# A change to a kernel

A Trainium2 kernel in raw Bass. Each change is traced through the code before it is run; then its result is given, and at the end why.

## The reference

~~~python
import numpy as np
import jax
import jax.numpy as jnp
def _softmax(x, axis=-1):
    return jax.nn.softmax(x, axis=axis)
def _gelu(x):
    return jax.nn.gelu(x, approximate=True)
def _silu(x):
    return jax.nn.silu(x)
def _sigmoid(x):
    return jax.nn.sigmoid(x)
def _layernorm(x, axis=-1, eps=1e-05):
    m = jnp.mean(x, axis=axis, keepdims=True)
    v = jnp.var(x, axis=axis, keepdims=True)
    return (x - m) / jnp.sqrt(v + eps)
def _scatter_add(tgt, idx, src, axis=0):
    return tgt.at[idx].add(src)
def _segment_sum(src, seg, n):
    return jax.ops.segment_sum(src, seg, n)
kernel_name = 'mk_adj_preln_d1_adj_r2_eeea70'
def setup_inputs(seed: int=0):
    np.random.seed(seed)
    _w = jnp.asarray
    def _rec_inputs():
        import jax
        import jax.numpy as jnp
        _gk = jax.random.key(seed)
        x = -0.0005207 + 1.001 * jax.random.normal(jax.random.fold_in(_gk, 1), (4096, 128), jnp.float32)
        _a = jax.random.bernoulli(jax.random.fold_in(_gk, 2), 0.00195312, (4096, 4096))
        adj = _a.astype(jnp.int32)
        return (x, adj)
    x, adj = _rec_inputs()
    def _L0_gnn_setup():
        import jax, jax.numpy as jnp
        import numpy as np
        ALPHA = 0.2
        MASK_VAL = -9000000000000000.0
        key = jax.random.key(seed)
        k1, k2, k3, k4 = jax.random.split(key, 4)
        N, Fin, Fout = (4096, 128, 128)
        h = jax.random.normal(k1, (N, Fin), dtype=jnp.float32)
        adj = jax.random.randint(k2, (N, N), 0, 2, dtype=jnp.int32)
        W = jax.random.normal(k3, (Fin, Fout), dtype=jnp.float32) * 0.06
        a = jax.random.normal(k4, (2 * Fout, 1), dtype=jnp.float32) * 0.06
        return {'h': h, 'adj': adj, 'W': W, 'a': a}
    _L0_gnn_all = _L0_gnn_setup()
    _L0_gnn_in = {k: v for k, v in _L0_gnn_all.items() if k in ('W', 'a')}
    del _L0_gnn_all
    return {'x': x, 'adj': adj, 'L0_gnn_W': _L0_gnn_in['W'], 'L0_gnn_a': _L0_gnn_in['a']}
def reference(x, adj, L0_gnn_W, L0_gnn_a):
    import jax
    import jax.numpy as jnp
    def _L0_gnn_ref(h, adj, W, a):
        import jax, jax.numpy as jnp
        import numpy as np
        ALPHA = 0.2
        MASK_VAL = -9000000000000000.0
        Fout = W.shape[1]
        Wh = h @ W
        a1, a2 = (a[:Fout, 0], a[Fout:, 0])
        e = (Wh @ a1)[:, None] + (Wh @ a2)[None, :]
        e = jnp.where(e > 0, e, ALPHA * e)
        e = jnp.where(adj > 0, e, MASK_VAL)
        attention = jax.nn.softmax(e, axis=1)
        h_prime = attention @ Wh
        return jax.nn.elu(h_prime)
    h = jnp.maximum(_layernorm(x, axis=-1), 0.0)
    x = x + _L0_gnn_ref(h, adj, L0_gnn_W, L0_gnn_a)
    return x
_drawn_inputs = setup_inputs
def setup_inputs(seed=0):
    import zlib
    import numpy as np
    out = dict(_drawn_inputs(seed))
    spreads = {}
    factors = {}
    for name, (base, spread) in spreads.items():
        noise = np.random.default_rng([zlib.crc32(name.encode()), seed]).standard_normal(out[name].shape)
        drawn = base * np.exp(spread * noise) if base else spread * noise
        out[name] = jnp.asarray(drawn.astype(out[name].dtype))
    for name, factor in factors.items():
        out[name] = (out[name] * factor).astype(out[name].dtype)
    return out
~~~

## The kernel

This version passes the check below. Parts that the changes do not touch are left out, as marked.

~~~python
from contextlib import ExitStack
import math
import concourse.bass as bass
from concourse import mybir
ALU = mybir.AluOpType
ACT = mybir.ActivationFunctionType
AX = mybir.AxisListType
F32 = mybir.dt.float32
F16 = mybir.dt.float16
BF16 = mybir.dt.bfloat16
I32 = mybir.dt.int32
U32 = mybir.dt.uint32
U8 = mybir.dt.uint8
P = 128
BT = 4
BLOCK = BT * P
CT = 2 * BT
CHUNK = CT * P
EPS = 1e-5
ALPHA = 0.2
B = 1.0 - ALPHA
LOG_WEIGHT = 7.5 * math.log(2.0)
LOG_VALUE = 10.0 * math.log(2.0)
SEED = 2.0 ** -50
WEIGHT_RANGE = (0.6, 60000.0)
VALUE_SQUARES = 60000.0 ** 2
VALUE_RMS = 4.0
MASKED = 9e15
RING = 4
QUARTER = 32
WORDS = 4
PT = 3
def bass_graph_attention(nc: bass.Bass, x: bass.AP, adj: bass.AP, w: bass.AP, a: bass.AP, out: bass.AP):
    N, F = x.shape
    T = N // P
    NB = N // BLOCK
    G = NB // 2
    C = N // CHUNK
    U = NB
    SETS = C - 2
    ORDER = [[*range(U)] if c < SETS else [0, 1, 4, 2, 5, 3, 6, 7] for c in range(C)]
    LOADS = [(c, u, None) for c in range(SETS) for u in range(U)]
    for c in range(SETS, C):
        LOADS += [(c, 0, None), (c, None, 0), (c, None, 1), (c, 1, None), (c, None, 2), (c, None, 3), (c, 2, None), (c, 3, None)]
    FILLED = [len([b for b in range(a % RING, a + 1, RING) if (LOADS[b][1] is None) == (LOADS[a][1] is None)]) for a in range(C * U)]
    V = F + 1
    W2 = F + 2
    VP = 160
    LO, HI = 0, 1
    BANKS = ((0, 3), (3, 6), (6, 8))
    assert F == P and w.shape == (F, F) and N == 4096
    x_v = x.rearrange("(b p q) f -> b p q f", p=P, q=BT)
    out_v = out.rearrange("(c b p q) f -> c p b q f", b=2, p=P, q=BT)
    adj_v = adj.rearrange("(c b p q) (u j) -> c b u p q j", b=2, p=P, q=BT, j=BLOCK)
    adj_lin = adj.rearrange("(c p t) (u j) -> c u p t j", p=P, t=CT, j=BLOCK)
    x_lin = x.rearrange("(c p t) f -> c p (t f)", p=P, t=CT)
    out_lin = out.rearrange("(c p t) f -> c p (t f)", p=P, t=CT)
    adj_set = adj.rearrange("(c h r t) (s k j) -> c s h k r t j", h=4, r=QUARTER, t=CT, k=4, j=BLOCK)
    adj_rows_v = adj.rearrange("(b p q) j -> b p q j", p=P, q=BT)
    out_rows_v = out.rearrange("(b p q) f -> b p q f", p=P, q=BT)
    with ExitStack() as ctx:
        def sb(name, shape, dt):
            return ctx.enter_context(nc.sbuf_tensor(name, shape, dt))
        def ps(name, shape, dt):
            return ctx.enter_context(nc.psum_tensor(name, shape, dt))
        def sem(name):
            return ctx.enter_context(nc.semaphore(name))
        first = sb("first", [P, 5 * CHUNK], F32)
        x_sb = first[:, 0:T * F].rearrange("p (t f) -> p t f", f=F)
        hn = first[:, T * F:5 * CHUNK].rearrange("p (b q f) -> p b q f", b=2, q=BT)
        moved = first[:, 2 * CHUNK:2 * CHUNK + T // 2 * VP]
        val_set = moved.bitcast(F16).rearrange("p (t e v) -> p t e v", t=T // 2, e=2)
        word_set = moved.rearrange("p (t e v) -> p t e v", t=T // 2, e=2)
        raw = sb("raw", [P, RING, CT, BLOCK], I32)
        mask = sb("mask", [P, RING, CT, BLOCK], U8)
        words = sb("words", [P, WORDS, CHUNK], F32)
        g_row = sb("g_row", [P, N], F32)
        val = sb("val", [P, T, 2, VP], F16)
        val_f32 = val[:].rearrange("p t e v -> p (t e v)").bitcast(F32)
        val_word = val_f32.rearrange("p (t e v) -> p t e v", t=T, e=2)
        wh_sb = sb("wh_sb", [P, T, W2], F32)
        second = sb("second", [P, 4 * CHUNK], F32)
        h_t = second[:, 0:2 * CHUNK].rearrange("p (b i) -> p b i", b=4)
        v32 = second[:, 2 * CHUNK:4 * CHUNK].rearrange("p (g t f) -> p g t f", g=2, t=CT)
        num = sb("num", [P, CT, V], F32)
        hp = sb("hp", [P, CT, F], F32)
        neg = sb("neg", [P, CT, F], F32)
        pos = v32[:, 0]
        w_sb = sb("w_sb", [P, W2], F32)
        wa_t = sb("wa_t", [P, W2], F32)
        a_sb = sb("a_sb", [2, F], F32)
        ident = sb("ident", [P, P], F32)
        ident_b = sb("ident_b", [P, P], BF16)
        log_weight = sb("log_weight", [P, 1], F32)
        log_value = sb("log_value", [P, 1], F32)
        step_bias = sb("step_bias", [P, 1], F32)
        warm = sb("warm", [P, 1], F32)
        stats = sb("stats", [P, T, 6], F32)
        twice = sb("twice", [P, T], F32)
        apart = sb("apart", [P, T], F32)
        spread_sq = sb("spread_sq", [P, T], F32)
        var4 = sb("var4", [P, T], F32)
        half_rstd = sb("half_rstd", [P, T], F32)
        minus_half = sb("minus_half", [P, CT], F32)
        gq = sb("gq", [P, 2, T], F32)
        gq_hi = sb("gq_hi", [P, 2, T], F32)
        gq_word = sb("gq_word", [P, 2, T], F32)
        dv = sb("dv", [P, T], F32)
        seed_row = sb("seed_row", [P, V], F32)
        rz = sb("rz", [P, CT], F32)
        ones = sb("ones", [P, 1], F32)
        squares = sb("squares", [P, G], F32)
        in_range = sb("in_range", [P, 2 * T + G], F32)
        above_low = sb("above_low", [P, 2 * T], F32)
        check = sb("check", [P, 2], F32)
        outside = sb("outside", [1, 2], F32)
        general = sb("general", [1, 1], I32)
        slot = [raw[:, s].rearrange("p t j -> p (t j)") for s in range(RING)]
        adj_rows = slot[1]
        score = slot[2].bitcast(F32)
        keep = slot[3].bitcast(F32)
        weights_t = keep.rearrange("p (t i) -> p t i", i=P)
        f2_row = g_row[:]
        row_max = sb("row_max", [P, 2], F32)
        row_sum = sb("row_sum", [P, 2], F32)
        x_tile, res_tile, hp_tile, pos_tile, neg_tile = hn[:, 0, 0], hn[:, 0, 1], hn[:, 0, 2], hn[:, 0, 3], hn[:, 1, 0]
        acc = ps("acc", [P, 4, 512], F32)
        mask_t = ps("mask_t", [P, 2, 2, 512], F32)
        aux = acc[:, 3, :]
        words_h = words[:].bitcast(F16).rearrange("p s (i e) -> p s i e", e=2)
        gq_word_h = gq_word[:].bitcast(F16).rearrange("p u (t e) -> p u t e", e=2)
        mask_pairs = mask[:].bitcast(BF16).rearrange("p s t (j h) -> p s t j h", h=2)
        maskt_pairs = mask_t[:].bitcast(BF16)
        maskt_quads = mask_t[:].rearrange("p s h x -> p s (h x)").bitcast(U32)
        maskt_fourths = mask_t[:].rearrange("p s h x -> p s (h x)").bitcast(U8).rearrange("p s (i e) -> p s e i", e=4)
        pairs = [second[:, 0:2 * CHUNK], second[:, 2 * CHUNK:4 * CHUNK], mask[:, 2:4].rearrange("p s t j -> p (s t j)").bitcast(F32)]
        pair_bytes = [b.bitcast(U8).rearrange("p (m h t x) -> p m h t x", m=2, h=4, t=CT) for b in pairs]
        pair_quads = [b.bitcast(U32).rearrange("p (m h t j) -> p m t h j", m=2, h=4, t=CT) for b in pairs]
        PAIRS = {SETS: (0, 1), SETS + 1: (2, 0)}
        maskt_bytes = mask_t[:].bitcast(U8).rearrange("p s h (i e) -> p s h i e", e=2)
        def acc_tile(t):
            return acc[:, t // PT, (t % PT) * V:(t % PT + 1) * V]
        def acc_bank(k):
            t0, t1 = BANKS[k]
            return acc[:, k, 0:(t1 - t0) * V].rearrange("p (t v) -> p t v", v=V)
        def projected(bank, n):
            return bank[:, 0:n * W2].rearrange("p (t f) -> p t f", f=W2)
        def group(g):
            return slice(g * CT, (g + 1) * CT)
        def turned_bank(b):
            return mask_t[:, 1, b % 2, :]
        def rows_of(c):
            if c < SETS:
                return x_sb[:, group(c)]
            t0 = T * VP // 2 + (c - SETS) * CHUNK
            return val_f32[:, t0:t0 + CHUNK].rearrange("p (t f) -> p t f", f=F)
        def is_set(c, u):
            return c >= SETS and u >= 4
        def turning(c, u):
            if c < SETS:
                return c * U + u + 1, c * U + u + 1 - RING
            i = SETS * U + (c - SETS) * 4 + u
            return i + 1, i + 1 - (RING if i < SETS * U + 2 else 2)
        def mask_slot(c, u):
            return u % RING if c < SETS else u % 2
        x_in = [sem(f"x_in{b}") for b in range(NB)]
        w_in = sem("w_in")
        raw_in = [[sem(f"raw_in{s}_{k}") for k in range(2)] for s in range(RING)]
        set_in = [sem(f"set_in{i}") for i in range(RING)]
        set_turned = sem("set_turned")
        pad_clear = sem("pad_clear")
        pad_ready = sem("pad_ready")
        val_moved = sem("val_moved")
        rows_in = [sem(f"rows_in{c}") for c in range(C)]
        seeded = sem("seeded")
        first_bytes = sem("first_bytes")
        act_bytes = sem("act_bytes")
        turned = sem("turned")
        words_ready = sem("words_ready")
        words_free = sem("words_free")
        acc_done = sem("acc_done")
        acc_free = sem("acc_free")
        ident_ready = sem("ident_ready")
        consts = sem("consts")
        warm_ready = sem("warm_ready")
        dve_chain = sem("dve_chain")
        mean_in = sem("mean_in")
        var_ready = sem("var_ready")
        rstd_ready = sem("rstd_ready")
        hn_dve = sem("hn_dve")
        hn_act = sem("hn_act")
        hn_pool = sem("hn_pool")
        wt_ps = sem("wt_ps")
        wt_ready = sem("wt_ready")
        wa_ps = sem("wa_ps")
        wa_ready = sem("wa_ready")
        ht_ps = sem("ht_ps")
        ht_ready = sem("ht_ready")
        wh_ps = sem("wh_ps")
        wh_ready = sem("wh_ready")
        exps_ready = sem("exps_ready")
        word_ready = sem("word_ready")
        v32_first = sem("v32_first")
        v32_ready = sem("v32_ready")
        vh_ready = sem("vh_ready")
        vl_first = sem("vl_first")
        vl_ready = sem("vl_ready")
        z_ready = sem("z_ready")
        spread_ps = sem("spread_ps")
        grow_ready = sem("grow_ready")
        wh_sum = sem("wh_sum")
        mean_ps = sem("mean_ps")
        mean_ready = sem("mean_ready")
        rz_ready = sem("rz_ready")
        hp_ready = sem("hp_ready")
        neg_ready = sem("neg_ready")
        pos_ready = sem("pos_ready")
        ex_ready = sem("ex_ready")
        sum_ready = sem("sum_ready")
        res_ready = sem("res_ready")
        less_one = sem("less_one")
        last_rz = sem("last_rz")
        last_pos = sem("last_pos")
        last_ex = sem("last_ex")
        last_res = sem("last_res")
        out_done = sem("out_done")
        squares_ready = sem("squares_ready")
        check_ready = sem("check_ready")
        check_ps = sem("check_ps")
        act_done = sem("act_done")
        pool_done = sem("pool_done")
        general_ready = sem("general_ready")
        gen_spread = sem("gen_spread")
        gen_row = sem("gen_row")
        gen_in = sem("gen_in")
        gen_step = sem("gen_step")
        gen_max = sem("gen_max")
        gen_exp = sem("gen_exp")
        gen_turned = sem("gen_turned")
        gen_copied = sem("gen_copied")
        gen_prod = sem("gen_prod")
        gen_neg = sem("gen_neg")
        gen_elu = sem("gen_elu")
        gen_res = sem("gen_res")
        gen_out = sem("gen_out")
        GEN_STEPS = 10
        OUT_DMAS = C - 1 + 3
        SP_QUARTERS, ACT_QUARTERS = (0, 1), (2, 3)
        MOVES = 4 * 4
        block = ctx.enter_context(nc.Block())
        def wait_bank(engine, c, k):
            if k < 2:
                engine.wait_ge(acc_done, 2 * c + k + 1)
            else:
                engine.wait_ge(words_free, U * BT * (c + 1))
        @block.sync
        def _(sp):
            def load_x(b):
                sp.dma_start(x_sb[:, b * BT:(b + 1) * BT, :], x_v[b]).then_inc(x_in[b], 16)
            def load_raw(at, k):
                c, u, _ = LOADS[at]
                rows = adj_v[c, k, u] if c < SETS else adj_lin[c, u][:, k * BT:(k + 1) * BT]
                sp.dma_start(raw[:, at % RING, k * BT:(k + 1) * BT], rows).then_inc(raw_in[at % RING][k], 16)
            def load_set(at):
                c, _, h = LOADS[at]
                for k in SP_QUARTERS:
                    sp.dma_start(raw[k * QUARTER:(k + 1) * QUARTER, at % RING], adj_set[c, 1, h, k]).then_inc(set_in[at % RING], 16)
            def move_values(k):
                for m in range(4):
                    sp.dma_start(val_set[k * QUARTER:(k + 1) * QUARTER, 4 * m:4 * m + 4],
                                 val[m * QUARTER:(m + 1) * QUARTER, (4 + k) * BT:(5 + k) * BT]).then_inc(val_moved, 16)
            def load_rows(c):
                sp.dma_start(rows_of(c).rearrange("p t f -> p (t f)"), x_lin[c]).then_inc(rows_in[c], 16)
            for b in range(4):
                load_x(b)
            load_raw(0, 0)
            for b in range(4, 6):
                load_x(b)
            load_raw(0, 1)
            for b in range(6, NB):
                load_x(b)
            for at in range(1, C * U):
                if LOADS[at][1] is None:
                    sp.wait_ge(act_bytes, 2 * (at - RING) + 1)
                    load_set(at)
                else:
                    for k in range(2):
                        if (at, k) == (RING, 0):
                            sp.wait_ge(first_bytes, 1)
                        elif at >= RING:
                            sp.wait_ge(act_bytes, 2 * (at - RING) + (1 if LOADS[at - RING][1] is None else k))
                        load_raw(at, k)
                if 18 <= at < 22:
                    if at == 18:
                        sp.wait_ge(vl_ready, G - 1)
                        sp.wait_ge(pad_ready, 2)
                        sp.wait_ge(ht_ps, NB)
                    move_values(at - 18)
                if at == 26:
                    sp.wait_ge(words_free, SETS * U * BT)
                    sp.wait_ge(val_moved, MOVES * 16)
                    load_rows(C - 2)
                    load_rows(C - 1)
            last = out_lin[C - 1].rearrange("p (t f) -> p t f", f=F)
            for k, (t0, t1) in enumerate(BANKS):
                sp.wait_ge(last_res, k + 1)
                sp.dma_start(last[:, t0:t1], rows_of(C - 1)[:, t0:t1]).then_inc(out_done, 16)
            sp.wait_ge(general_ready, 1)
            with sp.If(sp.value_load(general[0:1, 0:1], min_val=0, max_val=1) > 0):
                sp.wait_ge(out_done, 16 * OUT_DMAS)
                with sp.Fori(0, NB) as b:
                    with sp.Fori(0, BT) as q:
                        sp.wait_ge(gen_res, b * BT + q + 1)
                        sp.nop(nofuse=True)
                        sp.dma_start(adj_rows, adj_rows_v[bass.ds(b, 1), :, bass.ds(q, 1)].rearrange("g p q j -> (g p q) j")
                                     ).then_inc(gen_in, 16)
                        sp.dma_start(x_tile, x_v[bass.ds(b, 1), :, bass.ds(q, 1)].rearrange("g p q f -> (g p q) f")
                                     ).then_inc(gen_in, 16)
                        sp.wait_ge(gen_res, b * BT + q + 2)
                        sp.nop(nofuse=True)
                        sp.dma_start(out_rows_v[bass.ds(b, 1), :, bass.ds(q, 1)].rearrange("g p q f -> (g p q) f"), res_tile
                                     ).then_inc(gen_out, 16)
                        sp.wait_ge(gen_out, (b * BT + q + 1) * 16)
                        sp.nop(nofuse=True)
            sp.wait_ge(out_done, 16 * OUT_DMAS)
        @block.gpsimd
        def _(pool):
            nc.gpsimd.memset(ident[:], 0.0).then_inc(ident_ready, 1)
            pool.wait_ge(ident_ready, 1)
            nc.gpsimd.affine_select(out=ident[:], in_=ident[:], compare_op=ALU.not_equal, fill=1.0, base=0,
                                    pattern=[[-1, P]], channel_multiplier=1).then_inc(ident_ready, 1)
            pool.wait_ge(ident_ready, 2)
            nc.gpsimd.tensor_copy(ident_b[:], ident[:]).then_inc(ident_ready, 1)
            nc.gpsimd.memset(ones[:], 1.0)
            nc.gpsimd.memset(seed_row[:], SEED).then_inc(consts, 1)
            nc.gpsimd.memset(val_word[:, :, :, V // 2:VP // 2], 0.0).then_inc(pad_clear, 1)
            pool.sem_inc(hp_ready, 1)
            def inverse_deviation(i, t0, t1):
                pool.wait_ge(var_ready, i + 1)
                nc.gpsimd.tensor_tensor(half_rstd[:, t0:t1], var4[:, t0:t1], minus_half[:, 0:t1 - t0], ALU.pow).then_inc(rstd_ready, 1)
            def centre(b):
                pool.wait_ge(mean_in, b // 2 + 2)
                pool.wait_ge(ht_ps, b - 1)
                for q in range(2, BT):
                    t = b * BT + q
                    last = nc.gpsimd.tensor_scalar(hn[:, b % 2, q], x_sb[:, t], -2.0, twice[:, t:t + 1], ALU.mult, ALU.add)
                last.then_inc(hn_pool, 1)
            def weigh(g):
                pool.wait_ge(z_ready, 2)
                if g == 2:
                    pool.wait_ge(vl_first, 2)
                if g == 3:
                    pool.wait_ge(vl_ready, 1)
                nc.gpsimd.tensor_tensor(v32[:, g % 2], wh_sb[:, group(g), 0:F],
                                        dv[:, group(g)].unsqueeze(2).broadcast_to([P, CT, F]), ALU.mult).then_inc(v32_ready, 1)
                pool.wait_ge(vh_ready, g + 2)
                nc.gpsimd.tensor_tensor(val[:, group(g), 1, 0:F], v32[:, g % 2], val[:, group(g), 0, 0:F], ALU.subtract
                                        ).then_inc(vl_ready, 1)
            inverse_deviation(0, 0, BT)
            inverse_deviation(1, BT, CT)
            for g in range(1, G):
                centre(2 * g)
                centre(2 * g + 1)
                inverse_deviation(g + 1, g * CT, (g + 1) * CT)
            for g in range(1, G):
                weigh(g)
            pool.wait_ge(vl_ready, G - 1)
            total = v32[:, 0]
            nc.gpsimd.tensor_tensor(total, wh_sb[:, group(0), 0:F], wh_sb[:, group(1), 0:F], ALU.add).then_inc(wh_sum, 1)
            for g in range(2, G):
                pool.wait_ge(wh_sum, g - 1)
                nc.gpsimd.tensor_tensor(total, total, wh_sb[:, group(g), 0:F], ALU.add).then_inc(wh_sum, 1)
            for i, n in enumerate((4, 2, 1)):
                pool.wait_ge(wh_sum, G - 1 + i)
                nc.gpsimd.tensor_tensor(total[:, 0:n], total[:, 0:n], total[:, n:2 * n], ALU.add).then_inc(wh_sum, 1)
            def tail(c):
                if c >= 1:
                    pool.wait_ge(acc_free, 3 * c + 3)
                    nc.gpsimd.tensor_tensor(num[:], num[:], seed_row[:].unsqueeze(1).broadcast_to([P, CT, V]), ALU.add).then_inc(seeded, 1)
                pool.wait_ge(rz_ready, c + 1)
                nc.gpsimd.tensor_tensor(hp[:], num[:, :, 0:F], rz[:].unsqueeze(2).broadcast_to([P, CT, F]), ALU.mult
                                        ).then_inc(hp_ready, 1)
                pool.wait_ge(neg_ready, c + 1)
                nc.gpsimd.tensor_scalar(hp[:], hp[:], 0.0, -1.0, ALU.max, ALU.add).then_inc(pos_ready, 1)
                pool.wait_ge(pos_ready, c + 1)
                if c >= SETS:
                    pool.wait_ge(rows_in[c], 16)
                nc.gpsimd.tensor_tensor(hp[:], hp[:], rows_of(c), ALU.add).then_inc(sum_ready, 1)
                pool.wait_ge(sum_ready, c + 1)
                pool.wait_ge(ex_ready, c + 1)
                nc.gpsimd.tensor_tensor(rows_of(c), hp[:], neg[:], ALU.add).then_inc(res_ready, 1)
                pool.wait_ge(res_ready, c + 1)
            pool.wait_ge(squares_ready, G)
            for c in range(C - 1):
                tail(c)
            pool.wait_ge(rows_in[C - 1], 16)
            nc.gpsimd.tensor_scalar(hp[:], rows_of(C - 1), -1.0, None, ALU.add).then_inc(less_one, 1)
            pool.drain().then_inc(pool_done, 1)
        @block.scalar
        def _(act):
            act.dma_start(w_sb[:, 0:F], w).then_inc(w_in, 16)
            act.dma_start(a_sb[:], a.rearrange("(k o) e -> k (o e)", k=2)).then_inc(w_in, 16)
            act.wait_ge(consts, 6)
            nc.scalar.activation(warm[:], warm[:], ACT.Exp).then_inc(warm_ready, 1)
            def centre(b):
                act.wait_ge(mean_in, b + 1 if b < 2 else b // 2 + 2)
                if b >= 2:
                    act.wait_ge(ht_ps, b - 1)
                for q in range(2) if b >= 2 else range(2, BT):
                    t = b * BT + q
                    last = nc.scalar.activation(hn[:, b % 2, q], x_sb[:, t], ACT.Identity, scale=-2.0, bias=twice[:, t:t + 1])
                last.then_inc(hn_act, 1)
            def rectify(b):
                act.wait_ge(ht_ps, b + 1)
                if b >= 4:
                    act.wait_ge(wh_ps, 3 * (b // 2 - 2) + 3)
                nc.scalar.activation(h_t[:, b % 4], turned_bank(b), ACT.Relu, scale=-1.0).then_inc(ht_ready, 1)
            def exponentials(g0, g1):
                act.wait_ge(wh_ready, 3 * g1)
                tt = slice(g0 * CT, g1 * CT)
                f1, f2 = (wh_sb[:, tt, F + u] for u in range(2))
                for row, f, scale, bias in ((gq[:, 0, tt], f1, -B, log_weight), (gq[:, 1, tt], f2, B, log_weight),
                                            (dv[:, tt], f2, ALPHA, log_value)):
                    nc.scalar.activation(row, f, ACT.Exp, scale=scale, bias=bias[:, 0:1]).then_inc(exps_ready, 1)
            def high_values(g, t0, t1):
                if g == 0:
                    act.wait_ge(v32_first, t1 // BT)
                else:
                    act.wait_ge(v32_ready, g)
                nc.scalar.copy(val[:, g * CT + t0:g * CT + t1, 0, 0:F], v32[:, g % 2, t0:t1]).then_inc(vh_ready, 1)
            def to_bytes(c, u, k):
                at = LOADS.index((c, u, None))
                act.wait_ge(raw_in[at % RING][k], FILLED[at] * 16)
                if (c, u) >= (0, RING):
                    act.wait_ge(turned, turning(c, u)[1])
                nc.scalar.activation(mask[:, mask_slot(c, u), k * BT:(k + 1) * BT], raw[:, at % RING, k * BT:(k + 1) * BT], ACT.Sign,
                                     scale=1.0, bias=step_bias[:, 0:1]).then_inc(act_bytes, 1)
            def set_to_bytes(c, h):
                at = LOADS.index((c, None, h))
                act.wait_ge(set_in[at % RING], 64 * FILLED[at])
                for k in range(2):
                    if c == SETS:
                        act.wait_ge(mean_ps, 1)
                        act.wait_ge(wh_ps, 3 * G)
                    elif k == 0:
                        act.wait_ge(turned, SETS * U)
                    else:
                        act.wait_ge(set_turned, 2)
                    nc.scalar.activation(pair_bytes[PAIRS[c][k]][:, :, h],
                                         raw[:, at % RING, :, k * 256:(k + 1) * 256].rearrange("p t (m x) -> p m t x", m=2), ACT.Sign,
                                         scale=1.0, bias=step_bias[:, 0:1]).then_inc(act_bytes, 1)
            def load_set(at):
                if at < C * U and LOADS[at][1] is None:
                    c, _, h = LOADS[at]
                    act.wait_ge(act_bytes, 2 * (at - RING) + 1)
                    for k in ACT_QUARTERS:
                        act.dma_start(raw[k * QUARTER:(k + 1) * QUARTER, at % RING], adj_set[c, 1, h, k]).then_inc(set_in[at % RING], 16)
            def row_copy(g, k):
                act.wait_ge(spread_ps, 2 * g + k + 1)
                if g < SETS:
                    nc.scalar.copy(g_row[:, g * CHUNK + k * 512:g * CHUNK + (k + 1) * 512], mask_t[:, 0, k, :] if g == 0 else aux
                                   ).then_inc(grow_ready, 1)
                else:
                    nc.scalar.copy(g_row[:, g * CHUNK:(g + 1) * CHUNK].rearrange("p (l q k h) -> p k l q h", l=2, q=BT, k=2)[:, k],
                                   aux.rearrange("p (q h l) -> p l q h", q=BT, l=2)).then_inc(grow_ready, 1)
            def take_sums(c):
                if c >= 2:
                    act.wait_ge(hp_ready, c + 1)
                for k, (t0, t1) in enumerate(BANKS):
                    wait_bank(act, c, k)
                    nc.scalar.copy(num[:, t0:t1], acc_bank(k)).then_inc(acc_free, 1)
            def square(g):
                if g >= 1:
                    act.wait_ge(squares_ready, g)
                nc.scalar.activation(neg[:], val[:, group(g), 0, 0:F], ACT.Square, accum_out=squares[:, g:g + 1]
                                     ).then_inc(squares_ready, 1)
            centre(0)
            centre(1)
            act.wait_ge(wt_ps, 1)
            nc.scalar.copy(wa_t[:], aux[:, 0:W2]).then_inc(wt_ready, 1)
            rectify(0)
            act.wait_ge(wa_ps, 1)
            nc.scalar.copy(w_sb[:, F:W2], aux[:, F:W2]).then_inc(wa_ready, 1)
            rectify(1)
            centre(2)
            centre(3)
            exponentials(0, 1)
            rectify(2)
            rectify(3)
            row_copy(0, 0)
            row_copy(0, 1)
            high_values(0, 0, BT)
            to_bytes(0, 0, 1)
            centre(4)
            centre(5)
            rectify(4)
            rectify(5)
            high_values(0, BT, CT)
            centre(6)
            centre(7)
            to_bytes(0, 1, 0)
            rectify(6)
# ... lines 503 to 520 left out
            def tail(c):
                act.wait_ge(hp_ready, c + 2)
                nc.scalar.activation(neg[:], hp[:], ACT.Relu, scale=-1.0).then_inc(neg_ready, 1)
                act.wait_ge(neg_ready, c + 1)
                nc.scalar.activation(neg[:], neg[:], ACT.Exp, scale=-1.0).then_inc(ex_ready, 1)
            def store(c):
                act.wait_ge(res_ready, c + 1)
                if c < SETS:
                    act.dma_start(out_v[c].rearrange("p b q f -> p b (q f)"),
                                  rows_of(c).rearrange("p (b q) f -> p b (q f)", b=2)).then_inc(out_done, 16)
                else:
                    act.dma_start(out_lin[c], rows_of(c).rearrange("p t f -> p (t f)")).then_inc(out_done, 16)
            for at in range(U, C * U):
                c, u, h = LOADS[at]
                if u is None:
                    set_to_bytes(c, h)
                else:
                    for k in range(2):
                        to_bytes(c, u, k)
# ... lines 540 to 578 left out
        def _(dve):
            links = [0]
            def link(ins):
                links[0] += 1
                ins.then_inc(dve_chain, 1)
                dve.wait_ge(dve_chain, links[0])
# ... lines 585 to 589 left out
            def row_halves(b):
                dve.wait_ge(x_in[b], 16)
                for t in range(b * BT, (b + 1) * BT):
                    last = nc.vector.bn_stats(stats[:, t, :], x_sb[:, t, :])
                return last
            def moments(i, t0, t1):
                tt = slice(t0, t1)
                nc.vector.tensor_tensor(twice[:, tt], stats[:, tt, 1], stats[:, tt, 4], ALU.add).then_inc(mean_in, 1)
                link(nc.vector.tensor_tensor(apart[:, tt], stats[:, tt, 1], stats[:, tt, 4], ALU.subtract))
                nc.vector.scalar_tensor_tensor(spread_sq[:, tt], stats[:, tt, 2], F * EPS, stats[:, tt, 5], ALU.add, ALU.add)
                link(nc.vector.tensor_tensor(apart[:, tt], apart[:, tt], apart[:, tt], ALU.mult))
                nc.vector.scalar_tensor_tensor(var4[:, tt], spread_sq[:, tt], 4.0 / F, apart[:, tt], ALU.mult, ALU.add
                                               ).then_inc(var_ready, 1)
            def centre(b):
                dve.wait_ge(mean_in, b + 1)
                for q in range(2):
                    t = b * BT + q
                    last = nc.vector.tensor_scalar(hn[:, b % 2, q], x_sb[:, t], -2.0, twice[:, t:t + 1], ALU.mult, ALU.add)
                last.then_inc(hn_dve, 1)
            def keep_projected(g, k):
                t0, t1 = BANKS[k]
                tt = slice(g * CT + t0, g * CT + t1)
                dve.wait_ge(wh_ps, 3 * g + k + 1)
                dve.wait_ge(rstd_ready, g + 2 if g else 1 + (t1 > BT))
                nc.vector.tensor_tensor(wh_sb[:, tt], projected(acc[:, k, :], t1 - t0),
                                        half_rstd[:, tt].unsqueeze(2).broadcast_to([P, t1 - t0, W2]), ALU.mult).then_inc(wh_ready, 1)
            def make_words(g0, g1, exps):
                tt = slice(g0 * CT, g1 * CT)
                dve.wait_ge(exps_ready, exps - 1)
                link(nc.vector.tensor_scalar(gq_hi[:, :, tt].bitcast(U32), gq[:, :, tt].bitcast(U32), 0xFFFFE000, None,
                                             ALU.bitwise_and))
                nc.vector.tensor_copy(gq_word_h[:, :, tt, HI], gq_hi[:, :, tt]).then_inc(word_ready, 1)
                nc.vector.tensor_tensor(gq_word_h[:, :, tt, LO], gq[:, :, tt], gq_hi[:, :, tt], ALU.subtract).then_inc(word_ready, 1)
            def split_weights_sums(g0, g1, exps):
                tt = slice(g0 * CT, g1 * CT)
                dve.wait_ge(exps_ready, exps)
                dve.wait_ge(pad_clear, 1)
                link(nc.vector.tensor_copy(val[:, tt, 0, F], dv[:, tt]))
                nc.vector.tensor_tensor(val[:, tt, 1, F], dv[:, tt], val[:, tt, 0, F], ALU.subtract).then_inc(z_ready, 1)
                dve.wait_ge(word_ready, 4 if g0 else 2)
                nc.vector.tensor_copy(val_word[:, tt, 0, V // 2 + 1], gq_word[:, 1, tt]).then_inc(pad_ready, 1)
            def first_values(k):
                tt = slice(k * BT, (k + 1) * BT)
                dve.wait_ge(exps_ready, 3)
                nc.vector.tensor_tensor(v32[:, 0, tt], wh_sb[:, tt, 0:F], dv[:, tt].unsqueeze(2).broadcast_to([P, BT, F]), ALU.mult
                                        ).then_inc(v32_first, 1)
            def first_low_values(k):
                tt = slice(k * BT, (k + 1) * BT)
                dve.wait_ge(vh_ready, k + 1)
                nc.vector.tensor_tensor(val[:, tt, 1, 0:F], v32[:, 0, tt], val[:, tt, 0, 0:F], ALU.subtract).then_inc(vl_first, 1)
            def turn_set(c, i):
                m = ORDER[c][i] - 4
                if m == 0:
                    dve.wait_ge(act_bytes, 2 * LOADS.index((c, None, 3)) + 1)
                dve.wait_ge(words_ready, 4 * (c * U + i - 1))
                nc.vector.transpose(maskt_quads[:, i % 2].rearrange("p (t h r) -> p t h r", h=4, r=QUARTER),
                                    pair_quads[PAIRS[c][m // 2]][:, m % 2]).then_inc(set_turned, 1)
            def weights(c, i, q):
                n, u = c * U + i, ORDER[c][i]
                if q == 0:
                    if is_set(c, u):
                        dve.wait_ge(set_turned, (c - SETS) * 4 + u - 4 + 1)
                        dve.wait_ge(val_moved, MOVES * 16)
                    else:
                        dve.wait_ge(turned, turning(c, u)[0])
                if n >= 1:
                    dve.wait_ge(words_free, 4 * n + q - WORDS + 1)
                t = u * BT + q
                if is_set(c, u):
                    word, bytes_t = word_set[:, t - T // 2, 0, V // 2 + 1:V // 2 + 2], maskt_fourths[:, i % 2, q]
                else:
                    word, bytes_t = gq_word[:, 1, t:t + 1], maskt_bytes[:, i % 2, q // 2, :, q % 2]
                nc.vector.scalar_tensor_tensor(words[:, q], g_row[:, c * CHUNK:(c + 1) * CHUNK], word, bytes_t, ALU.max, ALU.mult
                                               ).then_inc(words_ready, 1)
            def take_sums(c):
                dve.wait_ge(hp_ready, c + 1)
                for k, (t0, t1) in enumerate(BANKS):
                    wait_bank(dve, c, k)
                    nc.vector.tensor_tensor(num[:, t0:t1], acc_bank(k), seed_row[:].unsqueeze(1).broadcast_to([P, t1 - t0, V]), ALU.add
                                            ).then_inc(acc_free, 1)
                dve.wait_ge(acc_free, 3 * c + 3)
                invert(c)
            def invert(c):
                if c >= 1:
                    dve.wait_ge(seeded, c)
                nc.vector.reciprocal(rz[:], num[:, :, F]).then_inc(rz_ready, 1)
# ... lines 676 to 684 left out
            dve.wait_ge(raw_in[0][0], 16)
            nc.vector.tensor_scalar(mask[:, 0, 0:BT], raw[:, 0, 0:BT], 0, None, ALU.is_gt).then_inc(first_bytes, 1)
            make_words(0, 1, 3)
            first_values(0)
# ... lines 689 to 709 left out
            for u in range(1, U):
                for q in range(BT):
# ... lines 712 to 715 left out
                    if (u, q) == (7, 2):
                        dve.wait_ge(mean_ps, 1)
                        dve.wait_ge(consts, 6)
                        nc.vector.tensor_scalar(seed_row[:, 0:F], aux[:, 0:F], SEED / N, None, ALU.mult).then_inc(mean_ready, 1)
                    weights(0, u, q)
            dve.wait_ge(mean_ready, 1)
            for c in range(1, C):
                dve.wait_ge(grow_ready, 2 * c + 2)
                for u in range(U):
                    for q in range(BT):
                        if q == BT - 1 and u < U - 1 and is_set(c, ORDER[c][u + 1]):
                            turn_set(c, u + 1)
                        weights(c, u, q)
# ... lines 729 to 733 left out
            W = 2 * T
            gq_all = gq[:].rearrange("p u t -> p (u t)")
            link(nc.vector.tensor_scalar(above_low[:], gq_all, WEIGHT_RANGE[0], None, ALU.is_ge))
            nc.vector.scalar_tensor_tensor(in_range[:, 0:W], gq_all, WEIGHT_RANGE[1], above_low[:], ALU.is_le, ALU.mult)
            link(nc.vector.tensor_scalar(in_range[:, W:W + G], squares[:], VALUE_SQUARES, None, ALU.is_le))
            nc.vector.tensor_reduce(check[:, 0:1], in_range[:], AX.X, ALU.add)
            nc.vector.tensor_reduce(check[:, 1:2], squares[:], AX.X, ALU.add).then_inc(check_ready, 1)
            def last_result(k):
                t0, t1 = BANKS[k]
                dve.wait_ge(last_ex, k + 1)
                nc.vector.scalar_tensor_tensor(rows_of(C - 1)[:, t0:t1], neg[:, t0:t1], 1.0, hp[:, t0:t1], ALU.min, ALU.add
                                               ).then_inc(last_res, 1)
# ... lines 746 to 760 left out
            dve.wait_ge(check_ps, 1)
            nc.vector.tensor_scalar(outside[:, 0:1], aux[0:1, 0:1], P * (W + G) - 0.5, None, ALU.is_lt)
            link(nc.vector.tensor_scalar(outside[:, 1:2], aux[0:1, 1:2], N * F * VALUE_RMS ** 2, None, ALU.is_lt))
            link(nc.vector.tensor_tensor(general[:], outside[:, 0:1], outside[:, 1:2], ALU.max))
            dve.wait_ge(act_done, 1)
            dve.wait_ge(pool_done, 1)
            dve.drain().then_inc(general_ready, 1)
            with dve.If(dve.value_load(general[0:1, 0:1], min_val=0, max_val=1) > 0):
# ... lines 769 to 771 left out
                with dve.Fori(0, T) as t:
                    step = [0]
                    def then(ins):
                        step[0] += 1
                        ins.then_inc(gen_step, 1)
                        dve.wait_ge(gen_step, t * GEN_STEPS + step[0])
                    dve.wait_ge(gen_in, (t + 1) * 32)
                    nc.vector.tensor_scalar(keep.rearrange("p (b q j) -> p b q j", b=NB, q=BT),
                                            adj_rows.rearrange("p (b j q) -> p b q j", b=NB, q=BT), 0, None, ALU.is_gt)
                    then(nc.vector.tensor_scalar(score, f2_row, wh_sb[:, bass.ds(t, 1), F:F + 1].rearrange("p t f -> p (t f)"), None,
                                                 ALU.add))
                    then(nc.vector.scalar_tensor_tensor(score, score, ALPHA, score, ALU.mult, ALU.max))
# ... lines 784 to 786 left out
                    then(nc.vector.tensor_reduce(row_max[:, 0:1], score, AX.X, ALU.max))
                    nc.vector.tensor_scalar(row_max[:, 1:2], row_max[:, 0:1], -1.0, None, ALU.mult).then_inc(gen_max, 1)
                    for half in range(2):
                        dve.wait_ge(gen_turned, 2 * t + half + 1)
# ... lines 791 to 794 left out
                    dve.wait_ge(gen_prod, t + 1)
                    then(nc.vector.tensor_scalar(hp_tile, mask_t[:, 1, 1, 0:F], row_sum[:, 1:2], None, ALU.mult))
                    nc.vector.tensor_scalar(neg_tile, hp_tile, 0.0, None, ALU.min).then_inc(gen_neg, 1)
                    then(nc.vector.tensor_scalar(pos_tile, hp_tile, 0.0, None, ALU.max))
                    then(nc.vector.tensor_tensor(pos_tile, pos_tile, x_tile, ALU.add))
                    dve.wait_ge(gen_elu, t + 1)
# ... lines 801 to 803 left out
        def _(pe):
            pe.wait_ge(ident_ready, 3)
            pe.wait_ge(consts, 6)
            def turn_x(b):
                pe.wait_ge(hn_act, b + 1)
                if b < 2:
                    pe.wait_ge(hn_dve, b + 1)
                else:
                    pe.wait_ge(hn_pool, b - 1)
                    pe.wait_ge(ht_ready, b - 1)
                for q in range(BT):
                    last = nc.tensor.transpose(turned_bank(b)[:, q * P:(q + 1) * P], hn[:, b % 2, q], ident[:])
                last.then_inc(ht_ps, 1)
            def project(g, k):
                t0, t1 = BANKS[k]
                pe.wait_ge(ht_ready, 2 * g + 1 + (t1 > BT))
                if g >= 1:
                    pe.wait_ge(wh_ready, 3 * (g - 1) + k + 1)
                bank = projected(acc[:, k, :], PT)
                for t in range(t0, t1):
                    last = nc.tensor.matmul(bank[:, t - t0], h_t[:, (2 * g + t // BT) % 4, (t % BT) * P:(t % BT + 1) * P], w_sb[:],
                                            start=True, stop=True)
                last.then_inc(wh_ps, 1)
            def spread_words(g, k):
                pe.wait_ge(word_ready, 4 if g else 2)
                bank = mask_t[:, 0, k, :] if g == 0 else aux
                for q in range(BT):
                    t = g * CT + k * BT + q
                    last = nc.tensor.transpose(bank[:, q * P:(q + 1) * P], gq_word[:, 0, t:t + 1].broadcast_to([P, P]), ident[:])
                last.then_inc(spread_ps, 1)
            def turn(c, i):
                n, u = c * U + i, ORDER[c][i]
                pe.wait_ge(act_bytes, 2 * LOADS.index((c, u, None)) + 1)
                if n >= 2:
                    pe.wait_ge(words_ready, 4 * (n - 1))
                for h in range(2):
                    for t in range(CT):
                        last = nc.tensor.transpose(maskt_pairs[:, i % 2, h, t * P:(t + 1) * P],
                                                   mask_pairs[:, mask_slot(c, u), t, :, h], ident_b[:])
                last.then_inc(turned, 1)
            def value_tile(c, i, q):
                u = ORDER[c][i]
                return val_set[:, (u - 4) * BT + q] if is_set(c, u) else val[:, u * BT + q]
            def product(c, i, q):
                n = c * U + i
                first = (i, q) == (0, 0)
                pe.wait_ge(words_ready, 4 * n + q + 1)
                if is_set(c, ORDER[c][i]):
                    pe.wait_ge(val_moved, MOVES * 16)
                v = value_tile(c, i, q)
                for t in range(CT):
                    if first and t % PT == 0:
                        if c == 0:
                            pe.wait_ge(wh_ready, 3 * (G - 1) + t // PT + 1)
                        else:
                            pe.wait_ge(acc_free, 3 * (c - 1) + t // PT + 1)
                    high = words_h[:, q, t * P:(t + 1) * P, HI]
# ... lines 861 to 881 left out
            def turn_ahead(c, i):
                if i == U - 1:
                    c, i = c + 1, -1
                if not is_set(c, ORDER[c][i + 1]):
                    turn(c, i + 1)
            def keep_awake(n):
                for _ in range(n):
                    nc.tensor.matmul(mask_t[:, 0, 0, :], ident_b[:], ident_b[:].unsqueeze(1).broadcast_to([P, BT, P]), start=True, stop=True)
# ... lines 890 to 947 left out
            for c in range(1, C):
                for u in range(U):
                    if (c, u) == (C - 1, U - 1):
                        last_product()
                    else:
                        turn_ahead(c, u)
                        for q in range(BT):
# ... lines 955 to 977 left out
_INS = ['x', 'adj', 'L0_gnn_W', 'L0_gnn_a']
_OUTS = [((4096, 128), 'float32')]
def kernel(**inputs):
# ... lines 981 to 986 left out
    for name in _INS:
        a = _np.ascontiguousarray(inputs[name])
        arrays[f"in_{name}_dram"] = a
        args.append(nc.dram_tensor(f"in_{name}_dram", a.shape, _mybir.dt.from_np(a.dtype), kind="ExternalInput").ap())
    for i, (shape, dtype) in enumerate(_OUTS):
        dt = _mybir.dt.from_np(_np.dtype(dtype))
        args.append(nc.dram_tensor(f"out_{i}_dram", shape, dt, kind="ExternalOutput").ap())
# ... lines 994 to 998 left out
~~~

## The check

Each version is built for the chip and then run in the instruction-level simulator with its race detector on. The run must end, and the outputs must be finite and agree with the reference within bounds. A version can fail by a data race, a semaphore race, a deadlock, NaN or inf, wrong values, a read of memory that it has not written, or a refusal by the build. The simulator fills memory that was never written with NaN and refuses most reads of bytes that still belong to an earlier tile.

## Change 1, to the kernel above

~~~diff
--- before.py
+++ after.py
@@ -37,7 +37,7 @@
     G = NB // 2
     C = N // CHUNK
     U = NB
-    SETS = C - 2
+    SETS = C - 1
     ORDER = [[*range(U)] if c < SETS else [0, 1, 4, 2, 5, 3, 6, 7] for c in range(C)]
     LOADS = [(c, u, None) for c in range(SETS) for u in range(U)]
     for c in range(SETS, C):
@@ -136,7 +136,7 @@
         pairs = [second[:, 0:2 * CHUNK], second[:, 2 * CHUNK:4 * CHUNK], mask[:, 2:4].rearrange("p s t j -> p (s t j)").bitcast(F32)]
         pair_bytes = [b.bitcast(U8).rearrange("p (m h t x) -> p m h t x", m=2, h=4, t=CT) for b in pairs]
         pair_quads = [b.bitcast(U32).rearrange("p (m h t j) -> p m t h j", m=2, h=4, t=CT) for b in pairs]
-        PAIRS = {SETS: (0, 1), SETS + 1: (2, 0)}
+        PAIRS = {SETS: (0, 1)}
         maskt_bytes = mask_t[:].bitcast(U8).rearrange("p s h (i e) -> p s h i e", e=2)
         def acc_tile(t):
             return acc[:, t // PT, (t % PT) * V:(t % PT + 1) * V]
@@ -296,10 +296,9 @@
                         sp.wait_ge(pad_ready, 2)
                         sp.wait_ge(ht_ps, NB)
                     move_values(at - 18)
-                if at == 26:
+                if at == C * U - 1:
                     sp.wait_ge(words_free, SETS * U * BT)
                     sp.wait_ge(val_moved, MOVES * 16)
-                    load_rows(C - 2)
                     load_rows(C - 1)
             last = out_lin[C - 1].rearrange("p (t f) -> p t f", f=F)
             for k, (t0, t1) in enumerate(BANKS):
~~~

### Trace

1. Hunks.
 - `SETS = C - 1` moves 2 to 3. It changes `ORDER`, `LOADS`, `FILLED`, `rows_of`, `is_set`, `turning`, `mask_slot`, `row_copy` and `store`.
 - `PAIRS = {SETS: (0, 1)}` leaves the buffers `second[0:2048]` and `second[2048:4096]`, used by chunk 3 only.
 - SP's row load moves from `at == 26` to `at == 31`. The `words_free` wait becomes 96, and `load_rows(C - 2)` goes.

2. Constants: T=32, NB=U=8, G=C=4, CHUNK=1024. `LOADS` has 24 whole entries, then 24:(3,0), 25:set 0, 26:set 1, 27:(3,1), 28:set 2, 29:set 3, 30:(3,2), 31:(3,3). The length is 32, equal to C*U. Set loads use slots 1, 2, 0, 1 with `FILLED` 1, 1, 1, 2. Four quarters of 16 each match `64 * FILLED[at]`. Entry 30 in slot 2 counts 2, 6, 10, 14, 18, 22, 30, so 7, and each `raw_in[2][k]` receives 7*16. The counts agree.

3. Do the mask slots still free correctly? `turning(3,0)` is i=24, giving (25, 21). Slot 0 was last turned by (2,4), count 21. (3,1) gives 22, which is (2,5). (3,2) gives 27-2=25 and (3,3) gives 26. Each names the previous holder. `set_turned` runs 1..4, since `(c - SETS) * 4 + u - 4 + 1` gives 1 for u=4 and 4 for u=7.

4. Are pairs 0 and 1 free for chunk 3? `set_to_bytes` takes the `c == SETS` branch and waits `mean_ps` 1 and `wh_ps` 12, covering the reads of `v32[:, 0]` and `h_t`. Pair 2 is unused, so the removed key is not looked up: `is_set` is true only for c=3.

5. Can SP's moved wait hang? At at=31 both raw halves are issued before `words_free` 96, which needs only the 24 groups of chunks 0 to 2. `val_moved` 256 comes from moves issued at 18..21. Nothing needed by chunk 2 lies behind the wait. `rows_of(3)` is now `val_f32` columns 2560..3583, tiles 16..22 of `val`. Their product reads in chunks 0 to 2 are finished at 96, and chunk 3 takes tiles 16 and up from `val_set`. Closed.

6. Does chunk 2 still have its layout? `row_copy` with g=2 copies straight, the loads use `adj_v`, and `store(2)` uses `out_v`. All three are the same (b p q) layout, so the permutation is consistent.

7. Where are the rows of chunk 2? `rows_of(2)` now takes `x_sb[:, group(2)]`, tiles 16..23, which are `first` columns 2048..3071. But `moved = first[:, 2 * CHUNK:2 * CHUNK + T // 2 * VP]` is columns 2048..4607, and `val_set` and `word_set` are views of it. The two overlap over all 1024 columns: value tiles 0..5 and part of 6.

8. Who writes there, and when? `move_values(at - 18)` runs at 18..21 after `vl_ready`, `pad_ready` and `ht_ps`. Those waits cover the early normalising uses of x, not the residual read. Pool's `tail(2)` does `tensor_tensor(hp[:], hp[:], rows_of(c), ALU.add)`. Its `if c >= SETS` is false for c=2, and the load of chunk 2's rows is gone. Pool therefore has no direct wait on the moves. Even if the moves have landed, the read returns packed fp16 value bits instead of x.

9. Who else uses the bytes? `tail(2)` then writes `rows_of(2)` with `tensor_tensor(rows_of(c), hp[:], neg[:], ALU.add)`. Chunk 3 has order 0, 1, 4, 2, 5, 3, 6, 7. PE's product at i=2 reads `val_set` tiles 0..3 and at i=4 tiles 4..7, after `words_ready` and `val_moved`. DVE reads `word_set` for the same tiles.

10. Is Pool's write ordered with those reads? PE's chunk 3 starts on `acc_free` 7..9. Pool's tail starts on `acc_free` 9, then `rz_ready` 3, `neg_ready` 3, `sum_ready` and `ex_ready` 3. The printed PE waits contain no `res_ready`, and Pool's contain no `words_free` or `acc_done` of chunk 3. Nothing printed orders the write with PE's reads in either direction. The Trainium skill's overview says engines are independent and unsynchronised access to one memory is a hazard.

11. The placement of `invert(2)` in DVE's chunk 3 loop and the bodies of `product` and `last_product` are partly left out. A late inversion could order Pool after DVE's early word reads. PE's value reads finish separately.

12. Ranking. Wrong output rows for chunk 2 are certain from step 8, because x is overwritten before the tail. The unordered Pool write against PE's reads of `val_set` is met during the run, before outputs are compared. The forecast is a data race on `first` columns 2048..3071, with wrong values as the result if hidden waits happen to order every access.

Verdict before the run: it fails with a data race (chance of passing: 3 in 100).

### Result

The version failed with a data race.

~~~text
RaceCondition: Single-core race (core 0)
WRITE(first) without proper synchronization with prior op READ(first) which is DVE instruction #208, but this WRITE is only synchronized with DVE instructions through #204.
Prior Instruction I-1195 : DVE TensorScalarPtr wait:S[words_free]>=101 out=[dt.float32@words_set:[[4096, 128], [1, 1024]]] in=[dt.float32@g_row_set+3072:[[4096, 128], [1, 1024]], dt.float32@first_set+2113:[[5120, 128], [1, 1]], dt.uint8@mask_t_set:[[8192, 128], [4, 1024]]] op0=AluOpType.max reverse0=False op1=AluOpType.mult reverse1=False apply_transpose=False is_tensor_scalar_addr=False is_scalar_tensor_tensor=True is_tensor_tensor_scan=False negate_second_output=False  update:S[words_ready]++1
Current Instruction I-375 :  PL TensorTensor wait:S[ex_ready]>=3 out=[dt.float32@first_set+2048:[[5120, 128], [1, 1024]]] in=[dt.float32@hp_set:[[1024, 128], [1, 1024]], dt.float32@neg_set:[[1024, 128], [1, 1024]]] op=AluOpType.add  update:S[res_ready]++1
~~~

## Trying a fix

Steps 7, 9 and 10 found this fault. Pool's I-375 is the final add of `tail(2)`, writing `first` from 2048. DVE's I-1195 reads word 2113 there, and Pool is synchronized through DVE #204, not #208. Chunk 2 needs a residual buffer outside `moved`, loaded in its block layout.

~~~diff
--- before.py
+++ after.py
@@ -151,7 +151,7 @@
             return mask_t[:, 1, b % 2, :]
         def rows_of(c):
-            if c < SETS:
+            if c < C - 2:
                 return x_sb[:, group(c)]
-            t0 = T * VP // 2 + (c - SETS) * CHUNK
+            t0 = T * VP // 2 + (c - C + 2) * CHUNK
             return val_f32[:, t0:t0 + CHUNK].rearrange("p (t f) -> p t f", f=F)
         def is_set(c, u):
@@ -271,5 +271,9 @@
                                  val[m * QUARTER:(m + 1) * QUARTER, (4 + k) * BT:(5 + k) * BT]).then_inc(val_moved, 16)
             def load_rows(c):
-                sp.dma_start(rows_of(c).rearrange("p t f -> p (t f)"), x_lin[c]).then_inc(rows_in[c], 16)
+                if c < SETS:
+                    for b in range(2):
+                        sp.dma_start(rows_of(c)[:, b * BT:(b + 1) * BT], x_v[2 * c + b]).then_inc(rows_in[c], 16)
+                else:
+                    sp.dma_start(rows_of(c).rearrange("p t f -> p (t f)"), x_lin[c]).then_inc(rows_in[c], 16)
             for b in range(4):
                 load_x(b)
@@ -297,4 +301,8 @@
                         sp.wait_ge(ht_ps, NB)
                     move_values(at - 18)
+                if at == 26:
+                    sp.wait_ge(words_free, SETS * U * BT)
+                    sp.wait_ge(val_moved, MOVES * 16)
+                    load_rows(C - 2)
                 if at == C * U - 1:
                     sp.wait_ge(words_free, SETS * U * BT)
@@ -383,6 +391,6 @@
                 nc.gpsimd.tensor_scalar(hp[:], hp[:], 0.0, -1.0, ALU.max, ALU.add).then_inc(pos_ready, 1)
                 pool.wait_ge(pos_ready, c + 1)
-                if c >= SETS:
-                    pool.wait_ge(rows_in[c], 16)
+                if c >= C - 2:
+                    pool.wait_ge(rows_in[c], 32 if c < SETS else 16)
                 nc.gpsimd.tensor_tensor(hp[:], hp[:], rows_of(c), ALU.add).then_inc(sum_ready, 1)
                 pool.wait_ge(sum_ready, c + 1)
~~~

Rows 2 and 3 take `val_f32` columns 2560 to 3583 and 3584 to 4607, below 5120. They are written only after `words_free` 96 and all moves. Pool waits for both block loads, 32 counts. The wait after load 26 needs only chunk 2, whose last group needs entry 24 turned, so it should not deadlock. The risk is in left-out ACT, PE and DVE lines: their order, or another count tied to the old `SETS`. Chance of passing: 77 in 100.

The patched version passed the check.

The run confirms that the patched version passes; it was not run on a chip. The patch cures the fault: chunk 2's rows leave `moved`, and Pool waits for 32 on `rows_in[2]`. It keeps `SETS` at 3 and gives up the removal of `load_rows(C - 2)`. SP's loads 27 to 31 now stand behind `words_free` 96. The forecast's doubt about left-out lines did not come true, and no hunk was tested alone.

## Why change 1 failed

The deciding rule is that overlapping accesses by two engines, at least one of them a write, need a semaphore order. The Trainium skill's overview calls unsynchronised access a hazard, and the check's message applies that rule here. Before the change, `rows_of(2)` lay in `val_f32` columns 2560..3583, filled after `words_free` 64 and `val_moved`, and Pool waited on `rows_in`. A chip would be harmed too: DVE can take result rows as weights, and the moves copy values over x rows that the residual needs.

The trace in hindsight. The forecast was right. Steps 7 and 9 decided it: the overlap of `rows_of(2)` with `moved`, and DVE's reads of `word_set`. Step 12 put PE's reads foremost, while the message names DVE's word read; that other pair was not reported. Step 11's doubt over left-out lines is settled: the message shows that Pool's ordering stops short of that read. The lost x rows were never compared in a run of the failing version; the patched version lacks that fault because it reloads chunk 2's rows elsewhere.

To carry over. When a constant selects between the original buffer and a reloaded copy, compute the byte range of every chunk's rows on each side of the threshold and compare it with what later reuses the original buffer, including readers on other engines.
